# A change to a kernel

A Trainium2 kernel in raw Bass. Each change is traced through the code before it is run; then its result is given, and at the end why.

## The inputs

From the reference program:

~~~python
kernel_name = 'mk_audio_tower_d1_tok_audfeat256_r4_9af0e5'
~~~

The reference program's inputs, by name, type and shape:

~~~text
x: float32 [128, 125, 64]
L0_tok_w: float32 [5, 1, 64]
L0_tok_b: float32 [64]
L0_tok_gamma: float32 [64]
L0_tok_beta: float32 [64]
L0_tok_alpha: float32 [64]
L0_attn_A_log: float32 [16]
L0_attn_D_param: float32 [64]
L0_attn_scale: float32 [64]
L0_attn_W_dt: float32 [64, 64]
L0_attn_b_dt: float32 [64]
L0_attn_W_B: float32 [16, 64]
L0_attn_b_B: float32 [16]
L0_attn_W_C: float32 [16, 64]
L0_attn_b_C: float32 [16]
L0_ffn_Wr: float32 [64, 64]
L0_ffn_br: float32 [64]
L0_ffn_W1: float32 [64, 64, 128]
L0_ffn_b1: float32 [64, 128]
L0_ffn_W2: float32 [64, 128, 64]
L0_ffn_b2: float32 [64, 64]
~~~

## The kernel

This version passes the check below. Parts that the changes do not touch are left out, as marked.

~~~python
from contextlib import ExitStack
import concourse.bass as bass
from concourse import mybir
F32 = mybir.dt.float32
I32 = mybir.dt.int32
U32 = mybir.dt.uint32
ALU = mybir.AluOpType
ACT = mybir.ActivationFunctionType
ET = mybir.EngineType
AX_X = mybir.AxisListType.X
P = 128
T_IN = 125
C = 64
TAPS = 5
L = 63
GL = 7
NG = L // GL
CHUNKS = 3
GPC = NG // CHUNKS
CL = GL * GPC
SL = 16
NSL = -(-L // SL)
PL = 8
NPL = -(-L // PL)
PUT = 3
N = 16
S = L + 1
DC = 16
NDC = C // DC
U = DC * S
BANK = 512
E = 64
HID = 128
TOK = P * L
ROW = 68
TILES = L + E - 1
PAIRS = TILES // 2
# ... lines 38 to 44 stand in the diff
DT_RESTART = 1e18
NPROJ = C + 2 * N
H_CR, HCP_CR, ADD_CR, G_CR, H2_CR = 4, 2, 2, 1, 1
RING = 4
WRING = 7
YRING = 4
WROW = HID + C + 1
OUT = 3 * C
CQ = -(-L // 8)
# ... lines 54 to 59 stand in the diff
    return k + 1 - dve_upto(k)
class Chain:
    def __init__(self, eng, sem, at=0):
        self.eng, self.sem, self.at = eng, sem, at
    def link(self, ins):
        ins.then_inc(self.sem, 1)
        self.at = self.at + 1
        self.eng.wait_ge(self.sem, self.at)
def build(nc, x, w, b, gamma, beta, alpha, A_log, D_param, scale, W_dt, b_dt, W_B, b_B, W_C, b_C,
          Wr, br, W1, b1, W2, b2, out):
# ... lines 70 to 72 left out
    with ExitStack() as ctx:
        def sb(name, shape, dt=F32):
            return ctx.enter_context(nc.sbuf_tensor(name, shape, dt))
        def sem(name):
            return ctx.enter_context(nc.semaphore(name))
        XPAIRS = L + 2
        x_w1 = sb("x_w1", [P, XPAIRS * P])
        hg = sb("hg", [P, L, C])
        xp1 = sb("xp1", [P, L, ROW])
        dt_t = sb("dt_t", [P, C * S])
        xt = sb("xt", [P, XPAIRS * P])
        us_lg = sb("us_lg", [P, C * S])
        bc = sb("bc", [P, 2 * N, S])
        w_ring = sb("w_ring", [P, 4, U])
        hh_ring = sb("hh_ring", [P, 5, U])
        ident = sb("ident", [P, P])
        ident2 = sb("ident2", [P, C])
        ones = sb("ones", [P, P])
        tri = sb("tri", [P, P])
        wconv = sb("wconv", [P, 3, C])
        wcol = sb("wcol", [P, 3])
# ... lines 94 to 100 stand in the diff
        eps = sb("eps", [P, 3])
        stats = sb("stats", [P, NG, 6])
        gn = sb("gn", [P, 5])
        pad_rows = sb("pad_rows", [P, 2 * UNIT * C])
        mx = sb("mx", [P, L, 8])
        mi = sb("mi", [P, L, 8], U32)
# ... lines 107 to 113 stand in the diff
        lsm = sb("lsm", [P, 7, L])
        gate2 = sb("gate2", [P, L])
        row_i = sb("row_i", [P, 4, L], I32)
        slot_i = sb("slot_i", [P, 2, L], I32)
        tile_no_i = sb("tile_no_i", [P, 1], I32)
        tile_no = sb("tile_no", [P, 1])
# ... lines 120 to 122 left out
        uT = xt[0:C + 1, 0:3 * GL * P].rearrange("p (k n) -> p k n", k=3)
        dt = dt_t[:, :]
        up = xt[:, C * S:2 * C * S]
        us3 = us_lg[:, :].rearrange("p (d s) -> p d s", s=S)
        logits = us_lg[:, 0:L * E].rearrange("p (l e) -> p l e", e=E)
        hh_flat = hh_ring[:, :, :].rearrange("p k n -> p (k n)")
        gtmp = hh_flat[:, 0:2 * SL * C].rearrange("p (k l d) -> p k l d", k=2, d=C)
        h_gamma = xt[:, 0:L * C].rearrange("p (l d) -> p l d", d=C)
# ... lines 131 to 143 stand in the diff
        w_in = x_w1[:, 0:o].rearrange("p (k t n) -> p k t n", k=WRING, n=WROW)
        rows_in = x_w1[:, o:o + RING * UNIT * P].rearrange("p (k q n) -> p k q n", k=RING, n=P)
        o += RING * UNIT * P
        xT_e = x_w1[:, o:o + 2 * P].rearrange("p (k n) -> p k n", k=2)
        o += 2 * P
        hT_e = x_w1[:, o:o + 4 * P].rearrange("p (k t n) -> p k t n", k=2, n=P)
        o += 4 * P
        y_e = x_w1[:, o:o + YRING * 2 * C].rearrange("p (k t d) -> p k t d", k=YRING, d=C)
        y1 = xt[:, 0:L * C].rearrange("p (l d) -> p l d", d=C)
        y2 = xt[:, L * C:2 * L * C].rearrange("p (l d) -> p l d", d=C)
        ps = ctx.enter_context(nc.psum_tensor("ps", [P, 8, BANK], F32))
        def banks(a, n):
            return ps[:, a:a + n, :].rearrange("p k n -> p (k n)")
        s_x = [sem(f"s_x{g}") for g in range(NG)]
# ... lines 158 to 162 left out
        s_moew = sem("s_moew")
        s_pack = sem("s_pack")
        s_padw = sem("s_padw")
        s_zero = sem("s_zero")
# ... lines 167 to 176 left out
        s_dve = sem("s_dve")
# ... lines 178 to 190 left out
        s_uTc = sem("s_uTc")
# ... lines 192 to 205 left out
        s_b = sem("s_b")
        s_h = sem("s_h")
        s_hcv = sem("s_hcv")
        s_hcp = sem("s_hcp")
        s_skip = sem("s_skip")
        s_add = sem("s_add")
# ... lines 212 to 217 stand in the diff
        s_stat = sem("s_stat")
        s_std = sem("s_std")
        s_nmr = sem("s_nmr")
        s_ln2 = sem("s_ln2")
        s_cnt = sem("s_cnt")
        s_tot = sem("s_tot")
# ... lines 224 to 227 left out
        s_slot = sem("s_slot")
        s_disp = [sem(f"s_disp{k}") for k in range(2)]
# ... lines 230 to 239 left out
        s_yl = [[sem(f"s_yl{k}_{g}") for g in range(NG)] for k in range(2)]
# ... lines 241 to 252 left out
        def settle(eng):
            eng.sem_inc(s_settled, 1)
# ... lines 255 to 260 left out
        def _(sp):
            flat = x.rearrange("b t c -> b (t c)")
            cut = [0] + [min((2 * GL * (g + 1) + 2), T_IN) for g in range(NG - 1)] + [T_IN]
            sp.dma_start(wcol[0:C, 0:1], w[4, 0, :].rearrange("(c a) -> c a", a=1)).then_inc(s_wcol, 16)
            for g in range(NG):
                a, z = cut[g] * C, cut[g + 1] * C
                sp.dma_start(x_w1[:, P + a:P + z], flat[:, a:z]).then_inc(s_x[g], 16)
            for v in range(2):
                half = slice(v * C, (v + 1) * C)
                sp.dma_start(wst[0:C, half], W_dt).then_inc(s_wproj, 16)
                sp.dma_start(wst[C:C + N, half], W_B).then_inc(s_wproj, 16)
                sp.dma_start(wst[C + N:NPROJ, half], W_C).then_inc(s_wproj, 16)
            for g in range(NG):
                sp.wait_ge(s_x[g], 16)
                sp.sem_inc(s_xready, 1)
            sp.wait_ge(s_pool, 5)
            for k in range(2):
                sp.dma_start(sorted_rows[k].rearrange("(p j t) r -> p j (t r)", p=P, t=2 * UNIT),
                             pad_rows[:, :].unsqueeze(1).broadcast_to([P, UNITS, 2 * UNIT * C])
                             ).then_inc(s_padw, 16)
            for k in range(2):
# ... lines 282 to 289 stand in the diff
            sp.dma_start(packed[:, :, HID + C:WROW], b1.unsqueeze(2), allow_slow_non_contiguous=True).then_inc(s_pack, 16)
            sp.wait_ge(s_zero, 7)
            for t in range(2):
                sp.dma_start(b2w[t * C:(t + 1) * C, t * C:(t + 1) * C], b2).then_inc(s_b2, 16)
            def load_weights(h, q, es):
                n = h * PAIRS + q
                if n >= WRING:
                    sp.wait_ge(s_yb, n - WRING + 1)
                for t in range(2):
                    sp.dma_start(w_in[:, n % WRING, t, :], packed[bass.ds(es[t], 1), :, :].rearrange("a p n -> (a p) n")
                                 ).then_inc(s_win[n % WRING], 16)
            def load_rows(h, u):
                n = h * UNITS + u
                if n >= RING:
                    g, v = (n - RING) // UNITS, (n - RING) % UNITS
                    sp.wait_ge(s_rT, g * PAIRS + min(UNIT * (v + 1), PAIRS))
# ... lines 306 to 308 left out
            sp.wait_ge(s_pack, 16 * 4)
            sp.wait_ge(s_xT, NG)
            u = 0
            for n in range(2 * PAIRS):
                h, q = n // PAIRS, n % PAIRS
                ahead = min(n - WRING + 2 + 2 * UNIT, 2 * PAIRS - 1)
                while n >= WRING and u <= unit_of(ahead) and (u < UNITS or n >= PAIRS):
                    if u % UNITS == 0:
                        sp.wait_ge(s_disp[u // UNITS], 16 * L)
                    load_rows(u // UNITS, u % UNITS)
                    u = u + 1
                if q == 0:
                    sp.wait_ge(s_tei, h + 1)
# ... lines 322 to 325 left out
            for g in range(NG):
                sp.wait_ge(s_fin, g + 1)
                sp.dma_start(out[:, g * GL:(g + 1) * GL, :], hg[:, g * GL:(g + 1) * GL, :]
                             ).then_inc(s_out, 16)
            sp.wait_ge(s_out, 16 * NG)
        @block.gpsimd
        def _(pool):
# ... lines 333 to 345 left out
            pool.iota(iota_e_i[:, :], [[1, E]], base=0, channel_multiplier=0).then_inc(s_consts, 1)
            pool.iota(tile_no_i[:, :], [[P, 1]], base=0, channel_multiplier=1).then_inc(s_consts, 1)
            pool.memset(us3[:, :, 0:1], 0.0).then_inc(s_consts, 1)
            pool.wait_ge(s_vecs, 16 * 6)
            for g in range(NG):
                span = slice(GL * g, GL * (g + 1))
# ... lines 352 to 359 left out
            for n in range(NSL):
                m = slab(n)
                pool.wait_ge(s_ln, min(2 * n + 2, NPL))
# ... lines 363 to 366 left out
            def make_w(c, k):
                if k == 0:
                    pool.wait_ge(s_up, c + 1)
                pool.wait_ge(s_h, c * N + k + 1)
                settle(pool)
                pool.tensor_tensor(w_ring[:, k % 4, :].rearrange("p (d s) -> p d s", s=S),
                                   up3[:, bass.ds(c * DC, DC), :],
                                   bc[:, k:k + 1, :].broadcast_to([P, DC, S]), ALU.mult).then_inc(s_w, 1)
            def chunk(c, last):
                for k in range(N):
# ... lines 377 to 380 left out
                    if not (last and k == N - 1):
                        pool.wait_ge(s_h, c * N + k + 1 + H_CR)
                        pool.wait_ge(s_add, c * (N + 1) + k + ADD_CR)
                        pool.tensor_tensor(hc_buf(k), h_buf(k),
                                           bc[:, N + k:N + k + 1, :].broadcast_to([P, DC, S]),
                                           ALU.mult).then_inc(s_hcp, 1)
            pool.wait_ge(s_bdiv, 1)
            make_w(0, 0)
            pool.wait_ge(s_up, 2)
            make_w(0, 1)
            pool.wait_ge(s_up, NDC)
# ... lines 392 to 408 stand in the diff
                for l in range(L):
                    pool.indirect_dma_start(
                        out=y[:, l, :], out_offset=None, in_=expert_out[k],
                        in_offset=bass.IndirectOffsetOnAxis(ap=slot_i[:, k, l:l + 1], axis=0)
                    ).then_inc(s_yl[k][l // GL], 16)
        @block.tensor
        def _(pe):
            def x_transposes(g, k):
                pe.wait_ge(s_xready, g + 1)
                t = banks(2 * k, 2)
                for j in range(GL):
                    last = pe.transpose(t[:, j * P:(j + 1) * P],
                                        x_w1[:, (GL * g + 1 + j) * P:(GL * g + 2 + j) * P], ident[:, :])
                last.then_inc(s_xT, 1)
            def conv(g, k):
                o = ps[:, 6 + [0, 1, 0][k], :]
                for j in range(GL + 2):
                    lo, hi = max(j - 2, 0), min(j, GL - 1)
                    m = lo - (j - 2)
                    last = pe.matmul(o[:, lo * C:(hi + 1) * C], xt[:, (GL * g + j) * P:(GL * g + j + 1) * P],
                                     wconv[:, m:m + hi - lo + 1, :],
                                     start=(j == 0), stop=(j == GL + 1), skip_group_check=True)
                last.then_inc(s_conv, 1)
            pe.wait_ge(s_ident, 1)
            pe.wait_ge(s_zero, 4)
# ... lines 434 to 436 left out
            for g in range(NG):
# ... lines 438 to 442 left out
                pe.wait_ge(s_xTc, min(g + 2, NG))
# ... lines 444 to 447 left out
            pe.transpose(ps[:, 0, 0:NPROJ], wst[:, :], ident[0:NPROJ, 0:NPROJ]).then_inc(s_wT, 1)
            pe.wait_ge(s_wcat, 2)
            pe.wait_ge(s_zero, 6)
            pe.wait_ge(s_y, NG)
            def project(g):
                pe.wait_ge(s_uTc, g + 1)
                if g >= 2:
                    pe.wait_ge(s_projc, g - 1)
                for j in range(PL // 2):
                    a = NPROJ * 2 * (j % 2)
                    last = pe.matmul(ps[:, 4 + 2 * (g % 2) + j // 2, a:a + 2 * NPROJ], uP[:, g % PUT, j * P:(j + 1) * P],
                                     wcat[:, :], start=True, stop=True)
                last.then_inc(s_proj, 1)
            for g in range(NPL):
                pe.wait_ge(s_ln, g + 1)
                if g >= 2:
                    pe.wait_ge(s_uTc, g - 1)
                for j in range(PL // 2):
                    a = (PL * g + 2 * j) * C
                    last = pe.transpose(ps[:, g % 2, j * P:(j + 1) * P], xn_flat[:, a:a + P], ident[:, :])
                last.then_inc(s_uT, 1)
# ... lines 469 to 471 left out
            pe.wait_ge(s_up, NDC)
            def ssm_sums(c, last):
                pe.wait_ge(s_h2, c + H2_CR)
                half = DC // 2
                for k in range(-1, N):
                    if k < 0:
                        pe.wait_ge(s_skip, DC * (c + 1))
                    elif last and k == N - 1:
                        pe.wait_ge(s_hcv, 1)
                    else:
                        pe.wait_ge(s_hcp, c * N + k + 1 + HCP_CR)
                    buf = 4 if k < 0 else 2 + k % 2
                    for i in range(2):
                        ins = pe.matmul(ps[:, i, :], ident[:, :], hh_ring[:, buf, i * BANK:(i + 1) * BANK],
                                        start=(k < 0), stop=(k == N - 1), skip_group_check=True)
                    ins.then_inc(s_add, 1)
                    if k < 0:
                        for i in range(2):
                            pe.matmul(ps[:, i, :].rearrange("p (d s) -> p d s", s=S)[:, :, 1:S], ident[:, :],
                                      hg[:, :, bass.ds(c * DC + i * half, half)].rearrange("p l d -> p d l"),
                                      start=False, stop=False, skip_group_check=True)
# ... lines 493 to 525 stand in the diff
            def rows_T(n):
                u = unit_of(n)
                if n % PAIRS % UNIT == 0:
                    pe.wait_ge(s_rows[u % RING], 16 * (u // RING + 1))
                pe.transpose(ps[:, n % 2, 0:P], rows_in[:, u % RING, n % PAIRS % UNIT, :], ident[:, :]).then_inc(s_rT, 1)
            def hidden(n):
                pe.wait_ge(s_win[n % WRING], 32 * (n // WRING + 1))
                pe.wait_ge(s_rTc, n + 1)
                for t in range(2):
                    last = pe.matmul(ps[:, 2 + 2 * (n % 2) + t, 0:P], w_in[t * C:(t + 1) * C, n % WRING, t, 0:HID],
                                     xT_e[t * C:(t + 1) * C, n % 2, :], start=True, stop=True)
                last.then_inc(s_hid, 1)
            def outputs(n):
# ... lines 539 to 542 left out
                for t in range(2):
                    last = pe.matmul(ps[:, 6 + n % 2, t * OUT:(t + 1) * OUT], hT_e[:, n % 2, t, :],
                                     w_in[:, n % WRING, t, 0:OUT], start=True, stop=True)
                last.then_inc(s_yps, 1)
# ... lines 547 to 557 left out
            def bias_of(q):
# ... lines 559 to 561 left out
                for j in range(4):
                    last = pe.matmul(ps[:, 4 + q % 2, j * P:(j + 1) * P], cT[:, q % 2, j * P:(j + 1) * P], b2w[:, :],
                                     start=True, stop=True)
                last.then_inc(s_cb, 1)
            for q in range(CQ):
# ... lines 567 to 569 left out
                for j in range(4):
                    last = pe.transpose(ps[:, q % 2, j * P:(j + 1) * P],
                                        comb[0][:, 8 * q + 2 * j:8 * q + 2 * j + 2, :].rearrange("p l e -> p (l e)"), ident[:, :])
                last.then_inc(s_cT, 1)
# ... lines 574 to 577 left out
        def _(act):
# ... lines 579 to 608 left out
            def normalise(g):
                act.wait_ge(s_nm, PL * g // SL + 1)
                for l in range(PL * g, min(PL * (g + 1), L)):
                    last = act.activation(xn[:, l, :], hg[:, l, :], ACT.Identity, scale=lsm[:, 5, l:l + 1],
# ... lines 613 to 645 left out
            for c, (t, d) in enumerate(parts):
                act.activation(r0[c], t, ACT.Exp, scale=-1.0).then_inc(s_r0, 1)
            act.wait_ge(s_acols, 4)
            def sum_out(c):
                act.wait_ge(s_add, (c + 1) * (N + 1) + ADD_CR)
                settle(act)
                act.activation(hg[:, :, bass.ds(c * DC, DC)].rearrange("p l d -> p d l"),
                               banks(0, 2).rearrange("p (d s) -> p d s", s=S)[:, :, 1:S], ACT.Copy
                               ).then_inc(s_h2, 1)
# ... lines 655 to 661 left out
            def exps(c, behind):
                for k in range(N):
                    d = dt[:, bass.ds(c * U, U)]
                    act.wait_ge(s_g, c * N + k + G_CR)
# ... lines 666 to 668 left out
                    act.activation(banks(6, 2), d, ACT.Tanh, scale=a_exp[:, 2, k:k + 1]).then_inc(s_th, 1)
                    act.wait_ge(s_h, c * N + k - 1 + H_CR)
# ... lines 671 to 673 left out
                    act.activation(banks(2 + 2 * (k % 2), 2), d, ACT.Exp, scale=a_exp[:, 1, k:k + 1]
                                   ).then_inc(s_dA, 1)
                    if k == 2 and behind:
                        sum_out(c - 1)
                    if k == 4 and c + 1 < NDC:
                        act.wait_ge(s_add, c * (N + 1) + 1 + ADD_CR)
                    if 4 <= k < 4 + DC // 2 and c + 1 < NDC:
                        skip(c + 1, 2 * (k - 4))
# ... lines 682 to 722 stand in the diff
                act.wait_ge(s_rT, n + 1)
                act.activation(xT_e[:, n % 2, :], ps[:, n % 2, 0:P], ACT.Copy).then_inc(s_rTc, 1)
            def relu_A(n):
                act.wait_ge(s_hid, n + 1)
                if n >= 2:
                    act.wait_ge(s_yps, n - 1)
                act.activation(hT_e[:, n % 2, 0, :], ps[:, 2 + 2 * (n % 2), 0:P], ACT.Relu,
# ... lines 730 to 747 left out
            for q in range(CQ):
# ... lines 749 to 751 left out
                act.activation(cT[:, q % 2, :], ps[:, q % 2, :], ACT.Copy).then_inc(s_cTc, 1)
        @block.vector
        def _(dve):
            ch = Chain(dve, s_dve)
            dve.memset(x_w1[:, 0:P], 0.0).then_inc(s_zero, 1)
            dve.memset(xt[:, 0:P], 0.0).then_inc(s_zero, 1)
# ... lines 758 to 764 stand in the diff
                dve.sem_inc(s, n)
            dve.memset(wcol[C:P, 0:1], 0.0).then_inc(s_dve, 1)
            dve.memset(eps[:, 0:1], EPS_GN).then_inc(s_dve, 1)
            dve.memset(eps[:, 1:2], EPS_LN).then_inc(s_dve, 1)
            dve.memset(eps[:, 2:3], 1.0).then_inc(s_dve, 1)
            dve.memset(dt.rearrange("p (d s) -> p d s", s=S)[:, :, 0:1], DT_RESTART).then_inc(s_dve, 1)
            dve.memset(bc[:, :, 0:1], 0.0).then_inc(s_dve, 1)
            ch.at = 6
            ch.link(dve.memset(xn[:, L, :], 0.0))
# ... lines 774 to 780 left out
            with dve.Fori(0, CHUNKS) as c:
                for k in range(GPC):
# ... lines 783 to 785 left out
                    dve.tensor_tensor(y, ps[:, 6 + [0, 1, 0][k], 0:GL * C].rearrange("p (l d) -> p l d", d=C),
                                      vecs[:, 0:1, :].broadcast_to([P, GL, C]), ALU.add).then_inc(s_y, 1)
                    dve.wait_ge(s_y, g + 1)
                    dve.bn_stats(stats[:, bass.ds(g, 1), :].rearrange("p a s -> p (a s)"),
                                 y.rearrange("p l d -> p (l d)")).then_inc(s_dve, 1)
            ch.at = 8 + NG
            dve.wait_ge(s_dve, ch.at)
# ... lines 793 to 796 left out
            dve.tensor_scalar(ps[:, 2, C:2 * C], vecs[:, 3, :], -1.0, None, ALU.add).then_inc(s_dve, 1)
# ... lines 798 to 801 left out
            dve.wait_ge(s_hgamma, NG)
            def group_norm(n):
# ... lines 804 to 809 left out
                dve.scalar_tensor_tensor(out=t, in0=h, scalar=0.0, in1=alpha_1.broadcast_to([P, w, C]),
                                         op0=ALU.min, op1=ALU.mult).then_inc(s_neg, 1)
# ... lines 812 to 826 left out
            def factors(n):
# ... lines 828 to 830 left out
                dve.scalar_tensor_tensor(out=lsm[:, 6, m], in0=lsm[:, 0, m], scalar=-0.5, in1=lsm[:, 5, m],
                                         op0=ALU.mult, op1=ALU.mult).then_inc(s_nm, 1)
            def projected(g):
# ... lines 834 to 836 left out
                for i, (k0, k1, w) in enumerate(cuts):
                    a = 1 + PL * g + 4 * k0
                    span = slice(a, a + (k1 - k0) * w)
                    bias = b_proj[:, :].unsqueeze(2).unsqueeze(3).broadcast_to([P, NPROJ, k1 - k0, w])
                    dve.tensor_tensor(dt3[:, :, span].rearrange("p n (k m) -> p n k m", m=w), t[:, 0:C, k0:k1, 0:w],
                                      bias[:, 0:C], ALU.add).then_inc(s_dve, 1)
                    ch.at = ch.at + 1
                    last = dve.tensor_tensor(bc[:, :, span].rearrange("p n (k m) -> p n k m", m=w), t[:, C:NPROJ, k0:k1, 0:w],
                                             bias[:, C:NPROJ], ALU.add)
                    if i + 1 < len(cuts):
                        last.then_inc(s_dve, 1)
                        ch.at = ch.at + 1
                last.then_inc(s_projc, 1)
            def magnitudes(n):
                m = slab(n)
                dve.wait_ge(s_dve, ch.at)
# ... lines 853 to 873 left out
            dve.wait_ge(s_projc, NPL)
            dve.wait_ge(s_acols, 1)
            dve.tensor_scalar(a_exp[:, 1, :], a_exp[:, 0, :], -1.0, None, ALU.mult).then_inc(s_acols, 1)
            dve.tensor_scalar(a_exp[:, 2, :], a_exp[:, 0, :], -0.5, None, ALU.mult).then_inc(s_acols, 1)
            dve.reciprocal(a_exp[:, 3, :], a_exp[:, 0, :]).then_inc(s_acols, 1)
            dve.wait_ge(s_acols, 4)
# ... lines 880 to 886 stand in the diff
                ch.link(dve.scalar_tensor_tensor(out=d, in0=d, scalar=0.0, in1=t, op0=ALU.max, op1=ALU.add))
                dve.tensor_scalar(d, d, DT_MIN, None, ALU.max).then_inc(s_dt, 1)
            dve.wait_ge(s_dt, NDC)
            for c, (t, d, v, u) in enumerate(parts):
                r = banks(6 - 2 * c, 2)
                dve.wait_ge(s_r0, c + 1)
                ch.link(dve.tensor_tensor(t, d, r, ALU.mult))
                ch.link(dve.scalar_tensor_tensor(out=r, in0=t, scalar=-2.0, in1=r, op0=ALU.add, op1=ALU.mult))
                dve.tensor_tensor(v, r, u, ALU.mult).then_inc(s_up, 1)
            def times_tanh(i, k):
# ... lines 897 to 899 left out
                dve.tensor_tensor(wv, banks(6, 2), wv, ALU.mult).then_inc(s_g, 1)
            def times_c(c, k):
                dve.wait_ge(s_h, c * N + k + 1 + H_CR)
                dve.wait_ge(s_add, c * (N + 1) + k + ADD_CR)
                dve.tensor_tensor(hc_buf(k), h_buf(k), bc[:, N + k:N + k + 1, :].broadcast_to([P, DC, S]),
                                  ALU.mult).then_inc(s_hcv, 1)
            def ssm_chunk(c, last):
                for k in range(N):
# ... lines 908 to 914 left out
                    if k + 1 < N or not last:
                        times_tanh(i + 1, k + 1)
                    dve.wait_ge(s_hcp, c * N + k - 1 + HCP_CR)
                    dve.wait_ge(s_b, i + 1)
                    dve.tensor_tensor_scan(hh_ring[:, k % 2, :], dA, wv, 0.0, ALU.mult, ALU.add
                                           ).then_inc(s_h, 1)
                if last:
                    times_c(c, N - 1)
            times_tanh(0, 0)
# ... lines 924 to 937 stand in the diff
                ch.at = ch.at + 2
                ch.link(dve.tensor_tensor(lsm[:, 1, span], even, odd, ALU.subtract))
                ch.link(dve.scalar_tensor_tensor(out=lsm[:, 1, span], in0=lsm[:, 1, span], scalar=C / 4.0,
# ... lines 941 to 986 stand in the diff
                dve.tensor_scalar(i[:, 1], i[:, 0], 7, 2 * UNIT - 1, ALU.logical_shift_right, ALU.bitwise_and
                                  ).then_inc(s_dve, 1)
                dve.tensor_scalar(i[:, 2], i[:, 0], P - 1, 3, ALU.bitwise_and, ALU.logical_shift_left
                                  ).then_inc(s_dve, 1)
                dve.tensor_scalar(i[:, 3], i[:, 0], 10, 10, ALU.logical_shift_right, ALU.logical_shift_left
                                  ).then_inc(s_dve, 1)
                ch.at = ch.at + 3
                dve.wait_ge(s_dve, ch.at)
# ... lines 995 to 1010 stand in the diff
                                          ALU.logical_shift_right))
                ch.link(dve.tensor_copy(tiles, small_i[:, :]))
                ch.link(dve.tensor_tensor_scan(ends, tiles, zero, 0.0, ALU.add, ALU.add))
                ch.link(dve.tensor_tensor(before, ends, tiles, ALU.subtract))
# ... lines 1015 to 1046 stand in the diff
            ch.link(dve.tensor_scalar(top[:, 4, :], top[:, 1, :], 1.0, None, ALU.add))
            ch.link(dve.reciprocal(top[:, 5, :], top[:, 4, :]))
            ch.link(dve.tensor_tensor(gate2[:, :], top[:, 1, :], top[:, 5, :], ALU.mult))
            def relu_B(n):
                dve.wait_ge(s_hid, n + 1)
                dve.tensor_scalar(hT_e[:, n % 2, 1, :], ps[:, 3 + 2 * (n % 2), 0:P],
                                  w_in[:, n % WRING, 1, HID + C:WROW], 0.0, ALU.add, ALU.max
# ... lines 1054 to 1067 left out
            for k in range(2):
                dve.memset(comb[k][:, L, :], 0.0).then_inc(s_dve, 1)
                ch.at = ch.at + 1
                for l in range(L):
                    last = dve.tensor_scalar(comb[k][:, l, :], iota_e[:, :], top[:, 2 + k, l:l + 1], gates[k][:, l:l + 1],
                                             ALU.is_equal, ALU.mult)
                    last.then_inc(s_dve, 1)
                ch.at = ch.at + L
            dve.wait_ge(s_dve, ch.at)
            for q in range(CQ):
                span = slice(8 * q, 8 * (q + 1))
                dve.tensor_tensor(comb[0][:, span, :], comb[0][:, span, :], comb[1][:, span, :], ALU.add
                                  ).then_inc(s_comb, 1)
            def gate_rows(k, g):
                span = slice(GL * g, GL * (g + 1))
# ... lines 1083 to 1089 left out
            for q in range(CQ):
# ... lines 1091 to 1094 left out
                dve.sem_inc(s_cbc, 1)
# ... lines 1096 to 1116 left out
~~~

## The check

Each version is built for the chip and then run in the instruction-level simulator with its race detector on. The run must end, and the outputs must be finite and agree with the reference within bounds. A version can fail by a data race, a semaphore race, a deadlock, NaN or inf, wrong values, a read of memory that it has not written, or a refusal by the build. The simulator fills memory that was never written with NaN and refuses most reads of bytes that still belong to an earlier tile.

## Change 1, to the kernel above

~~~diff
--- before.py
+++ after.py
@@ -38,7 +38,12 @@
 UNIT = 4
 UNITS = -(-PAIRS // UNIT)
 UROWS = 2 * UNIT * P
-CUTS = (0, 1, 4, NG)
+QG = 8
+NQ = -(-L // QG)
+QCUTS = (0, 1, 4, NQ)
+PARTS = ((0, 8), (8, 24), (24, 40), (40, L))
+RUNS = ((0, 32), (32, 56), (56, L))
+QN = 3
 EPS_GN = 0.001
 EPS_LN = 1e-05
 DT_MIN = 1e-19
@@ -54,6 +59,12 @@
 IDS = 32
 def slab(n):
     return slice(SL * n, min(SL * (n + 1), L))
+def span_of(g):
+    return slice(QG * g, min(QG * (g + 1), L))
+def part_of(g):
+    return [QG * g < z for a, z in PARTS].index(True)
+def run_of(g):
+    return [QG * g < z for a, z in RUNS].index(True)
 def unit_of(n):
     return (n // PAIRS) * UNITS + (n % PAIRS) // UNIT
 def pool_upto(k):
@@ -94,7 +105,8 @@
         wst = sb("wst", [NPROJ, 2 * C])
         wcat = sb("wcat", [P, 2 * NPROJ])
         b_proj = sb("b_proj", [P, NPROJ])
-        wr = sb("wr", [C + 1, P])
+        wr = sb("wr", [P, P])
+        br_b = sb("br_b", [P, E])
         vecs = sb("vecs", [P, 6, C])
         a_log = sb("a_log", [P, N])
         a_exp = sb("a_exp", [P, 4, N])
@@ -107,7 +119,7 @@
         top = sb("top", [P, 7, L])
         iota_e = sb("iota_e", [P, E])
         iota_e_i = sb("iota_e_i", [P, E], I32)
-        seg = sb("seg", [P, 3, CHUNKS, E])
+        seg = sb("seg", [P, 2, len(RUNS), E])
         small = sb("small", [P, 7, E])
         small_i = sb("small_i", [P, E], I32)
         lstat = sb("lstat", [P, L, 6])
@@ -131,13 +143,15 @@
         xn_flat = xp1[:, :, :].rearrange("p l r -> p (l r)")
         xn = xn_flat[:, 0:(L + 1) * C].rearrange("p (l d) -> p l d", d=C)
         uP = x_w1[:, 0:PUT * PL // 2 * P].rearrange("p (k n) -> p k n", k=PUT)
-        mask = [v.rearrange("p (c e l) -> p c e l", c=CHUNKS, l=CL)
-                for v in (hh_flat[:, 0:E * L], xt[:, C * S:C * S + E * L])]
+        def runs(v):
+            return [v[:, E * a:E * z].rearrange("p (e l) -> p e l", e=E) for a, z in RUNS]
+        mask = [runs(v) for v in (hh_flat[:, 0:E * L], xt[:, C * S:C * S + E * L])]
         w_flat = w_ring[:, :, :].rearrange("p k n -> p (k n)")
         tmp = w_flat
         tmp3 = tmp.rearrange("p (d s) -> p d s", s=S)
         dt3 = dt.rearrange("p (d s) -> p d s", s=S)
-        rank = [v.rearrange("p (c e l) -> p c e l", c=CHUNKS, l=CL) for v in (w_flat[:, 0:E * L], xt[:, 0:E * L])]
+        rank = [runs(v) for v in (w_flat[:, 0:E * L], xt[:, 0:E * L])]
+        nT = xt[:, 0:3 * BANK].rearrange("p (k n) -> p k n", k=3)
         comb = [v.rearrange("p (l e) -> p l e", e=E) for v in (us_lg[:, 0:(L + 1) * E], hh_flat[:, 0:(L + 1) * E])]
         cT = w_flat[:, 0:2 * BANK].rearrange("p (k n) -> p k n", k=2)
         o = WRING * 2 * WROW
@@ -212,6 +226,8 @@
         s_h2 = sem("s_h2")
         s_lg = sem("s_lg")
         s_lgc = sem("s_lgc")
+        s_lgr = sem("s_lgr")
+        s_ln2q = sem("s_ln2q")
         s_ediff = sem("s_ediff")
         s_eexp = sem("s_eexp")
         s_gate = sem("s_gate")
@@ -282,8 +298,10 @@
                 sp.dma_start(expert_out[k].rearrange("(u p t) d -> u p t d", p=P, t=2 * UNIT)[UNITS - 1, :, TILES % (2 * UNIT):, :],
                              pad_rows[:, 0:(2 * UNIT - TILES % (2 * UNIT)) * C].rearrange("p (t d) -> p t d", d=C)
                              ).then_inc(s_padw, 16)
-            sp.dma_start(wr[0:C, 0:E], Wr).then_inc(s_moew, 16)
-            sp.dma_start(wr[C:C + 1, 0:E], br.rearrange("(a e) -> a e", a=1)).then_inc(s_moew, 16)
+            sp.wait_ge(s_zero, 6)
+            for t in range(2):
+                sp.dma_start(wr[t * C:(t + 1) * C, t * E:(t + 1) * E], Wr).then_inc(s_moew, 16)
+            sp.dma_start(br_b[:, :], br.rearrange("(a e) -> a e", a=1).broadcast_to([P, E])).then_inc(s_moew, 16)
             for s in range(2):
                 sp.dma_start(packed[:, s * C:(s + 1) * C, 0:HID], W1).then_inc(s_pack, 16)
             sp.dma_start(packed[:, :, HID:HID + C], W2).then_inc(s_pack, 16)
@@ -392,17 +410,31 @@
             with pool.Fori(0, NDC - 1) as c:
                 chunk(c, False)
             chunk(NDC - 1, True)
+            pool.wait_ge(s_moew, 16 * 3)
+            def normalise2(g):
+                m = slice(span_of(g).stop - QN, span_of(g).stop)
+                scale, shift = (lsm[:, i, m].unsqueeze(2).broadcast_to([P, QN, C]) for i in (5, 6))
+                pool.wait_ge(s_nmr, part_of(g) + 1)
+                ch.link(pool.tensor_tensor(xn[:, m, :], hg[:, m, :], scale, ALU.mult))
+                pool.tensor_tensor(xn[:, m, :], xn[:, m, :], shift, ALU.add).then_inc(s_ln2q, 1)
+            def add_bias(g):
+                v = logits[:, span_of(g), :]
+                pool.wait_ge(s_lgr, g + 1)
+                pool.tensor_tensor(v, v, br_b[:, :].unsqueeze(1).broadcast_to([P, v.shape[1], E]), ALU.add
+                                   ).then_inc(s_lgc, 1)
+            normalise2(0)
+            for g in range(1, NQ):
+                normalise2(g)
+                add_bias(g - 1)
+            add_bias(NQ - 1)
             pool.wait_ge(s_padw, 64)
             for k in range(2):
                 for l in range(L):
-                    if l % GL == 0:
-                        if k == 0:
-                            pool.wait_ge(s_ln2, l // GL + 1)
-                    if l % GL == 0 and l // GL in CUTS:
-                        pool.wait_ge(s_slot, (len(CUTS) - 1) * k + 1 + CUTS.index(l // GL))
+                    if l % QG == 0 and l // QG in QCUTS:
+                        pool.wait_ge(s_slot, (len(QCUTS) - 1) * k + 1 + QCUTS.index(l // QG))
                     pool.indirect_dma_start(
                         out=sorted_rows[k], out_offset=bass.IndirectOffsetOnAxis(ap=slot_i[:, k, l:l + 1], axis=0),
-                        in_=xp1[:, l, 0:C], in_offset=None).then_inc(s_disp[k], 16)
+                        in_=xn[:, l, :], in_offset=None).then_inc(s_disp[k], 16)
             for k, y in enumerate((y1, y2)):
                 for j in range(YRING):
                     pool.wait_ge(s_st[j], 16 * (((k + 1) * PAIRS + YRING - 1 - j) // YRING))
@@ -493,33 +525,39 @@
             with pe.Fori(0, NDC - 1) as c:
                 ssm_sums(c, False)
             ssm_sums(NDC - 1, True)
-            pe.wait_ge(s_moew, 16 * 2)
-            pe.wait_ge(s_h2, NDC + H2_CR)
+            pe.wait_ge(s_moew, 16 * 3)
+            pe.wait_ge(s_h2, NDC - 1 + len(PARTS) + H2_CR)
             def logits_of(g):
                 pe.wait_ge(s_uTc, NPL + g + 1)
                 if g >= 2:
-                    pe.wait_ge(s_lgc, g - 1)
-                t = banks(4 + 2 * (g % 2), 2)
-                for j in range(GL):
-                    last = pe.matmul(t[:, j * P:(j + 1) * P], uT[:, g % GPC, j * P:(j + 1) * P], wr[:, :],
+                    pe.wait_ge(s_lgr, g - 1)
+                for j in range(QG // 2):
+                    last = pe.matmul(ps[:, 4 + g % 2, j * P:(j + 1) * P], nT[:, g % 3, j * P:(j + 1) * P], wr[:, :],
                                      start=True, stop=True)
                 last.then_inc(s_lg, 1)
-            for g in range(NG):
+            for g in range(NQ):
                 pe.wait_ge(s_ln2, g + 1)
+                pe.wait_ge(s_ln2q, g + 1)
                 if g >= 2:
                     pe.wait_ge(s_uTc, NPL + g - 1)
-                t = banks(2 * (g % 2), 2)
-                for j in range(GL):
-                    last = pe.transpose(t[0:C + 1, j * P:(j + 1) * P], xp1[:, g * GL + j, 0:C + 1], ident[:, :])
+                for j in range(QG // 2):
+                    l = QG * g + 2 * j
+                    last = pe.transpose(ps[:, g % 2, j * P:(j + 1) * P], xn[:, l:l + 2, :].rearrange("p l d -> p (l d)"),
+                                        ident[:, :])
                 last.then_inc(s_uT, 1)
                 if g > 0:
                     logits_of(g - 1)
-            logits_of(NG - 1)
+            logits_of(NQ - 1)
+            pe.wait_ge(s_uTc, NPL + NQ)
             for k in range(2):
-                pe.wait_ge(s_cnt, k + 1)
-                pe.wait_ge(s_uTc, NPL + NG)
-                pe.matmul(ps[:, 0, 0:E], ones[:, :], small[:, 0, :], start=True, stop=True).then_inc(s_tot, 1)
-                pe.matmul(ps[:, 1, 0:E], tri[:, :], small[:, 0, :], start=True, stop=True).then_inc(s_tot, 1)
+                for c in range(len(RUNS)):
+                    first, last = c == 0, c == len(RUNS) - 1
+                    pe.wait_ge(s_cnt, len(RUNS) * k + c + 1)
+                    one = pe.matmul(ps[:, 0, 0:E], ones[:, :], seg[:, 0, c, :], start=first, stop=last)
+                    two = pe.matmul(ps[:, 1, 0:E], tri[:, :], seg[:, 0, c, :], start=first, stop=last)
+                    if last:
+                        one.then_inc(s_tot, 1)
+                        two.then_inc(s_tot, 1)
                 pe.wait_ge(s_te, k + 1)
                 pe.transpose(ps[0:1, 2, 0:P], tile_e[:, k:k + 1], ident[:, :]).then_inc(s_teT, 1)
             pe.wait_ge(s_tei, 2)
@@ -682,41 +720,47 @@
                         skip(c + 1, 2 * (k - 4) + 1)
             for c in range(NDC):
                 exps(c, c > 0)
-            sum_out(NDC - 1)
+            act.wait_ge(s_add, NDC * (N + 1) + ADD_CR)
+            for a, z in PARTS:
+                act.activation(hg[:, a:z, (NDC - 1) * DC:C].rearrange("p l d -> p d l"),
+                               banks(0, 2).rearrange("p (d s) -> p d s", s=S)[:, :, 1 + a:1 + z], ACT.Copy
+                               ).then_inc(s_h2, 1)
             def std(c):
-                span = slice(CL * c, CL * (c + 1))
+                span = slice(*PARTS[c])
                 act.wait_ge(s_stat, c + 1)
                 act.activation(lsm[:, 4, span], lsm[:, 3, span], ACT.Sqrt, scale=1.0 / C, bias=eps[:, 1:2]
                                ).then_inc(s_std, 1)
             def norm(g):
-                act.wait_ge(s_nmr, g // GPC + 1)
-                for l in range(GL * g, GL * (g + 1)):
-                    last = act.activation(xp1[:, l, 0:C], hg[:, l, :], ACT.Identity, scale=lsm[:, 5, l:l + 1],
+                act.wait_ge(s_nmr, part_of(g) + 1)
+                for l in range(QG * g, span_of(g).stop - QN):
+                    last = act.activation(xn[:, l, :], hg[:, l, :], ACT.Identity, scale=lsm[:, 5, l:l + 1],
                                           bias=lsm[:, 6, l:l + 1])
                 last.then_inc(s_ln2, 1)
-            def uT2_copy(g):
+            def nT_copy(g):
                 act.wait_ge(s_uT, NPL + g + 1)
-                if g >= GPC:
-                    act.wait_ge(s_lg, g - GPC + 1)
-                act.activation(uT[:, g % GPC, :], banks(2 * (g % 2), 2)[0:C + 1, 0:GL * P], ACT.Copy
-                               ).then_inc(s_uTc, 1)
+                if g >= 3:
+                    act.wait_ge(s_lg, g - 2)
+                act.activation(nT[:, g % 3, :], ps[:, g % 2, :], ACT.Copy).then_inc(s_uTc, 1)
             def logits_copy(g):
+                n = span_of(g).stop - QG * g
                 act.wait_ge(s_lg, g + 1)
-                act.activation(logits[:, GL * g:GL * (g + 1), :],
-                               banks(4 + 2 * (g % 2), 2)[:, 0:GL * P].rearrange("p (l n) -> p l n", n=P)[:, :, 0:E],
-                               ACT.Copy
-                               ).then_inc(s_lgc, 1)
+                act.activation(logits[:, span_of(g), :], ps[:, 4 + g % 2, 0:n * E].rearrange("p (l e) -> p l e", e=E),
+                               ACT.Copy).then_inc(s_lgr, 1)
             std(0)
             norm(0)
-            for g in range(NG + 1):
-                if g % GPC == 0 and g // GPC + 1 < CHUNKS:
-                    std(g // GPC + 1)
-                if g + 1 < NG:
-                    norm(g + 1)
-                if g < NG:
-                    uT2_copy(g)
-                if g > 0:
-                    logits_copy(g - 1)
+            std(1)
+            nT_copy(0)
+            logits_copy(0)
+            norm(1)
+            std(2)
+            nT_copy(1)
+            for g in range(2, NQ):
+                norm(g)
+                if g == 3:
+                    std(3)
+                logits_copy(g - 1)
+                nT_copy(g)
+            logits_copy(NQ - 1)
             act.wait_ge(s_ediff, 1)
             act.activation(top[:, 1, :], top[:, 0, :], ACT.Exp).then_inc(s_eexp, 1)
             def xT_copy(n):
@@ -758,7 +802,7 @@
             dve.memset(xt[:, (L + 1) * P:(L + 2) * P], 0.0).then_inc(s_zero, 1)
             dve.memset(x_w1[:, P + T_IN * C:(L + 2) * P], 0.0).then_inc(s_zero, 1)
             dve.memset(wcat[:, :], 0.0).then_inc(s_zero, 1)
-            dve.memset(wr[:, E:P], 0.0).then_inc(s_zero, 1)
+            dve.memset(wr[:, :], 0.0).then_inc(s_zero, 1)
             dve.memset(b2w[:, :], 0.0).then_inc(s_zero, 1)
             for s, n in ((s_h, H_CR), (s_hcp, HCP_CR), (s_g, G_CR), (s_h2, H2_CR),
                          (s_add, ADD_CR)):
@@ -880,7 +924,6 @@
             dve.tensor_tensor(bc[:, 0:N, :], bc[:, 0:N, :], a_exp[:, 3, :].unsqueeze(2).broadcast_to([P, N, S]),
                               ALU.mult).then_inc(s_bdiv, 1)
             dve.wait_ge(s_us, NSL)
-            ch.link(dve.memset(xp1[:, :, C:C + 1], 1.0))
             parts = [[v[:, c * U:(c + 1) * U] for v in (tmp, dt, up, us_lg)] for c in range(NDC)]
             for c, (t, d, v, u) in enumerate(parts):
                 dve.wait_ge(s_lnp, c + 1)
@@ -924,14 +967,17 @@
             with dve.Fori(0, NDC - 1) as c:
                 ssm_chunk(c, False)
             ssm_chunk(NDC - 1, True)
-            dve.wait_ge(s_h2, NDC + H2_CR)
             dve.wait_ge(s_consts, 3)
+            iota_p, zero_p = ps[:, 6, 0:E], ps[:, 6, E:E + 1]
+            base_p = ps[:, 3, 0:len(RUNS) * E].rearrange("p (c e) -> p c e", e=E)
             def stats_of(c):
-                for l in range(CL * c, CL * (c + 1)):
+                a, z = PARTS[c]
+                dve.wait_ge(s_h2, NDC - 1 + c + 1 + H2_CR)
+                for l in range(a, z):
                     dve.bn_stats(lstat[:, l, :], hg[:, l, :]).then_inc(s_dve, 1)
-                ch.at = ch.at + CL
+                ch.at = ch.at + z - a
                 dve.wait_ge(s_dve, ch.at)
-                span = slice(CL * c, CL * (c + 1))
+                span = slice(a, z)
                 even, odd = lstat[:, span, 1], lstat[:, span, 4]
                 dve.tensor_tensor(lsm[:, 0, span], even, odd, ALU.add).then_inc(s_dve, 1)
                 dve.tensor_tensor(lsm[:, 2, span], lstat[:, span, 2], lstat[:, span, 5], ALU.add).then_inc(s_dve, 1)
@@ -941,46 +987,54 @@
                                                  in1=lsm[:, 1, span], op0=ALU.mult, op1=ALU.mult))
                 dve.tensor_tensor(lsm[:, 3, span], lsm[:, 1, span], lsm[:, 2, span], ALU.add).then_inc(s_stat, 1)
             def scales_of(c):
-                span = slice(CL * c, CL * (c + 1))
+                span = slice(*PARTS[c])
                 dve.wait_ge(s_std, c + 1)
                 ch.link(dve.reciprocal(lsm[:, 5, span], lsm[:, 4, span]))
                 dve.scalar_tensor_tensor(out=lsm[:, 6, span], in0=lsm[:, 0, span], scalar=-0.5, in1=lsm[:, 5, span],
                                          op0=ALU.mult, op1=ALU.mult).then_inc(s_nmr, 1)
-            stats_of(0)
-            for c in range(CHUNKS):
-                if c + 1 < CHUNKS:
-                    stats_of(c + 1)
-                scales_of(c)
             dve.tensor_copy(iota_e[:, :], iota_e_i[:, :]).then_inc(s_dve, 1)
             dve.tensor_copy(tile_no[:, :], tile_no_i[:, :]).then_inc(s_dve, 1)
             ch.at = ch.at + 2
+            stats_of(0)
+            ch.link(dve.tensor_copy(iota_p, iota_e[:, :]))
+            ch.link(dve.memset(zero_p, 0.0))
+            scales_of(0)
+            stats_of(1)
+            scales_of(1)
+            stats_of(2)
+            cnt, base = (seg[:, i] for i in range(2))
+            tot01, tiles, ends, before, zero, under = (small[:, i, :] for i in range(6))
+            ch.link(dve.memset(zero, 0.0))
             def rank_of(k, c):
-                span = slice(CL * c, CL * (c + 1))
-                ch.link(dve.tensor_copy(top[:, 2 + k, span], mi[:, span, k]))
-                m = mask[k][:, c]
-                flat = m.rearrange("p e l -> p (e l)")
-                iota, other = (iota_e[:, :], flat) if k == 0 else (iota_p, zero_p.broadcast_to([P, E * CL]))
-                ch.link(dve.tensor_tensor(m, iota.unsqueeze(2).broadcast_to([P, E, CL]),
-                                          top[:, 2 + k:3 + k, span].broadcast_to([P, E, CL]), ALU.is_equal))
-                ch.link(dve.tensor_tensor_scan(rank[k][:, c].rearrange("p e l -> p (e l)"), flat, other, 0.0,
-                                               ALU.add, ALU.max if k == 0 else ALU.add))
-            def choose(c):
-                for g in range(GPC * c, GPC * (c + 1)):
-                    dve.wait_ge(s_lgc, g + 1)
-                    for l in range(GL * g, GL * (g + 1)):
-                        dve.max(mx[:, l, :], logits[:, l, :]).then_inc(s_dve, 1)
-                    ch.at = ch.at + GL
-                    dve.wait_ge(s_dve, ch.at)
-                    for l in range(GL * g, GL * (g + 1)):
-                        dve.max_index(mi[:, l, :], mx[:, l, :], logits[:, l, :]).then_inc(s_dve, 1)
-                    ch.at = ch.at + GL
+                a, z = RUNS[c]
+                n = z - a
+                ch.link(dve.tensor_copy(top[:, 2 + k, a:z], mi[:, a:z, k]))
+                m, r = mask[k][c], rank[k][c]
+                ch.link(dve.tensor_tensor(m, iota_p.unsqueeze(2).broadcast_to([P, E, n]),
+                                          top[:, 2 + k:3 + k, a:z].broadcast_to([P, E, n]), ALU.is_equal))
+                ch.link(dve.tensor_tensor_scan(r.rearrange("p e l -> p (e l)"), m.rearrange("p e l -> p (e l)"),
+                                               zero_p.broadcast_to([P, E * n]), 0.0, ALU.add, ALU.add))
+                dve.tensor_copy(cnt[:, c, 0:1], r[:, 0:1, n - 1]).then_inc(s_dve, 1)
+                dve.tensor_tensor(cnt[:, c, 1:E], r[:, 1:E, n - 1], r[:, 0:E - 1, n - 1], ALU.subtract).then_inc(s_dve, 1)
+                ch.at = ch.at + 2
                 dve.wait_ge(s_dve, ch.at)
-                rank_of(0, c)
-            upto, cnt, base = (seg[:, i] for i in range(3))
-            tot, tot01, tiles, ends, before, zero, under = (small[:, i, :] for i in range(7))
-            ch.link(dve.memset(zero, 0.0))
-            iota_p, zero_p = ps[:, 6, 0:E], ps[:, 6, E:E + 1]
-            base_p = ps[:, 3, 0:CHUNKS * E].rearrange("p (c e) -> p c e", e=E)
+                dve.sem_inc(s_cnt, 1)
+                ch.link(dve.tensor_tensor(base[:, c], cnt[:, c], r[:, :, n - 1], ALU.subtract))
+                if c > 0:
+                    ch.link(dve.tensor_tensor(base[:, c], base[:, c], cnt[:, 0] if c == 1 else tot01, ALU.add))
+                if c == 1:
+                    ch.link(dve.tensor_tensor(tot01, cnt[:, 0], cnt[:, 1], ALU.add))
+            def choose(g):
+                v = span_of(g)
+                dve.wait_ge(s_lgc, g + 1)
+                for l in range(v.start, v.stop):
+                    dve.max(mx[:, l, :], logits[:, l, :]).then_inc(s_dve, 1)
+                ch.at = ch.at + v.stop - v.start
+                dve.wait_ge(s_dve, ch.at)
+                for l in range(v.start, v.stop):
+                    dve.max_index(mi[:, l, :], mx[:, l, :], logits[:, l, :]).then_inc(s_dve, 1)
+                ch.at = ch.at + v.stop - v.start
+                dve.wait_ge(s_dve, ch.at)
             def rows_of(k, a, z):
                 i = row_i[:, :, a:z]
                 ch.link(dve.tensor_copy(i[:, 0], top[:, 6, a:z]))
@@ -995,16 +1049,6 @@
                 ch.link(dve.tensor_tensor(i[:, 1], i[:, 1], i[:, 2], ALU.bitwise_or))
                 dve.tensor_tensor(slot_i[:, k, a:z], i[:, 1], i[:, 3], ALU.bitwise_or).then_inc(s_slot, 1)
             def place(k):
-                ch.link(dve.tensor_copy(upto, rank[k][:, :, :, CL - 1]))
-                dve.tensor_copy(cnt[:, :, 0:1], upto[:, :, 0:1]).then_inc(s_dve, 1)
-                ch.at = ch.at + 1
-                ch.link(dve.tensor_tensor(cnt[:, :, 1:E], upto[:, :, 1:E], upto[:, :, 0:E - 1], ALU.subtract))
-                ch.link(dve.tensor_tensor(tot01, cnt[:, 0], cnt[:, 1], ALU.add))
-                dve.tensor_tensor(tot, tot01, cnt[:, 2], ALU.add).then_inc(s_cnt, 1)
-                ch.link(dve.tensor_tensor(base, cnt, upto, ALU.subtract))
-                dve.tensor_tensor(base[:, 1], base[:, 1], cnt[:, 0], ALU.add).then_inc(s_dve, 1)
-                dve.tensor_tensor(base[:, 2], base[:, 2], tot01, ALU.add).then_inc(s_dve, 1)
-                ch.at = ch.at + 2
                 dve.wait_ge(s_tot, 2 * k + 2)
                 ch.link(dve.tensor_scalar(small_i[:, :], ps[:, 0, 0:E], float(P - 1), None, ALU.add))
                 ch.link(dve.tensor_scalar(small_i[:, :], small_i[:, :], P.bit_length() - 1, None,
@@ -1015,32 +1059,38 @@
                 ch.link(dve.scalar_tensor_tensor(out=before, in0=before, scalar=float(P), in1=ps[:, 1, 0:E],
                                                  op0=ALU.mult, op1=ALU.add))
                 ch.link(dve.scalar_tensor_tensor(out=base_p, in0=base, scalar=-1.0,
-                                                 in1=before.unsqueeze(1).broadcast_to([P, CHUNKS, E]),
+                                                 in1=before.unsqueeze(1).broadcast_to([P, len(RUNS), E]),
                                                  op0=ALU.add, op1=ALU.add))
-                for g in range(NG):
-                    c, a = g // GPC, GL * (g % GPC)
-                    m = mask[k][:, c, :, a:a + GL]
-                    span = slice(GL * g, GL * (g + 1))
-                    r = ps[:, 4 + g % 2, 0:E * GL].rearrange("p (e l) -> p e l", l=GL)
-                    ch.link(dve.tensor_tensor(r, base_p[:, c].unsqueeze(2).broadcast_to([P, E, GL]),
-                                              rank[k][:, c, :, a:a + GL], ALU.add))
+                for g in range(NQ):
+                    v = span_of(g)
+                    c, n = run_of(g), v.stop - v.start
+                    a = v.start - RUNS[c][0]
+                    m = mask[k][c][:, :, a:a + n]
+                    r = ps[:, 4 + g % 2, 0:E * n].rearrange("p (e l) -> p e l", l=n)
+                    ch.link(dve.tensor_tensor(r, base_p[:, c].unsqueeze(2).broadcast_to([P, E, n]),
+                                              rank[k][c][:, :, a:a + n], ALU.add))
                     ch.link(dve.tensor_tensor(m, r, m, ALU.mult))
-                    ch.link(dve.tensor_reduce(top[:, 6, span], m.rearrange("p e l -> p l e"), AX_X, ALU.add))
-                    if g + 1 in CUTS[1:]:
-                        rows_of(k, GL * CUTS[CUTS.index(g + 1) - 1], GL * (g + 1))
+                    ch.link(dve.tensor_reduce(top[:, 6, v], m.rearrange("p e l -> p l e"), AX_X, ALU.add))
+                    if g + 1 in QCUTS:
+                        rows_of(k, QG * QCUTS[QCUTS.index(g + 1) - 1], v.stop)
                 ch.link(dve.tensor_scalar(under, ends, tile_no[:, 0:1], None, ALU.is_le))
                 dve.tensor_reduce(tile_e[:, k:k + 1], under, AX_X, ALU.add).then_inc(s_te, 1)
                 dve.wait_ge(s_teT, k + 1)
                 dve.tensor_scalar(te[:, k * P:(k + 1) * P], ps[0:1, 2, 0:P], float(E - 1), None, ALU.min
                                   ).then_inc(s_tei, 1)
-                dve.wait_ge(s_slot, (len(CUTS) - 1) * (k + 1))
-            for c in range(CHUNKS):
-                choose(c)
-            ch.link(dve.tensor_copy(iota_p, iota_e[:, :]))
-            ch.link(dve.memset(zero_p, 0.0))
+                dve.wait_ge(s_slot, (len(QCUTS) - 1) * (k + 1))
+            for g in range(NQ):
+                choose(g)
+                if g == 0:
+                    scales_of(2)
+                    stats_of(3)
+                if g == 1:
+                    scales_of(3)
+                if span_of(g).stop == RUNS[run_of(g)][1]:
+                    rank_of(0, run_of(g))
             place(0)
             dve.tensor_tensor(top[:, 0, :], mx[:, :, 1], mx[:, :, 0], ALU.subtract).then_inc(s_ediff, 1)
-            for c in range(CHUNKS):
+            for c in range(len(RUNS)):
                 rank_of(1, c)
             place(1)
             dve.wait_ge(s_eexp, 1)
~~~

### Trace

1. The hunks, in order.
   - Constants: `QG=8`, `NQ=8`, `QCUTS=(0,1,4,8)`, `PARTS`, `RUNS`, `QN=3`, with helpers `span_of`, `part_of`, `run_of`.
   - SBUF: `wr` becomes [128,128], `br_b` [128,64] is new, and `seg` shrinks to [P,2,3,E].
   - Views: `mask` and `rank` become per-run lists, and `nT` covers xt[0:1536].
   - Semaphores: `s_lgr` and `s_ln2q` are new.
   - SP: two block-diagonal loads of Wr and a broadcast of br, all on `s_moew`, after `s_zero` 6.
   - Pool: `normalise2`, `add_bias`, and dispatch from `xn`.
   - PE: logits by token pairs in banks 0/1 and 4/5; counts accumulated over runs in banks 0 and 1.
   - ACT: the last `sum_out` in four parts, then a new order of `std`, `norm`, `nT_copy`, `logits_copy`.
   - DVE: the whole `wr` zeroed, the ones column removed, statistics by part, early `iota_p`/`zero_p` in bank 6, `rank_of` with counts, and a new main loop.

2. Helpers. `span_of(7)` is 56..63, seven tokens. `part_of` gives 0,1,1,2,2,3,3,3 for g=0..7. `run_of` gives 0,0,0,0,1,1,1,2. Run widths are 32, 24 and 7, which sum to 63. `E*a:E*z` tiles 0..4032 without overlap.

3. Does the weight load race with its memset? The memsets on `s_zero` are x_w1 head, xt head, xt tail, x_w1 tail, wcat, wr, b2w, so wr is the sixth. `sp.wait_ge(s_zero, 6)` covers it provided they complete in issue order; the Trainium skill describes the Vector queue as strict FIFO. The two Wr blocks land at [0:64,0:64] and [64:128,64:128]. Three DMAs give 48, which is what PE and Pool wait for (`16 * 3`).

4. The split `sum_out`. `s_h2` starts at credit 1 and three full chunks bring it to 4. The parts bring it to 5, 6, 7, 8. `stats_of(c)` waits for `NDC - 1 + c + 1 + H2_CR` = 5+c. PE waits for 4-1+4+1 = 8, so no transpose writes bank 0 while ACT still reads it. Each part writes hg rows a:z only, disjoint from the rows that earlier statistics read. This closes.

5. Bank 6 for `iota_p`. The last tanh values there were read by `times_tanh` on DVE, whose increments of `s_g` DVE waits for in `ssm_chunk`. The new logits use `4 + g % 2`, banks 4 and 5 only, so the early write is not overwritten. MoE outputs in banks 6 and 7 come after `pe.wait_ge(s_tei, 2)`, past `rank_of(1, c)`. This closes.

6. Pool's operands are `xn`, `hg`, `lsm`, `logits`, `br_b`, all SBUF, so the ban on PSUM for GpSimd is respected. `normalise2` handles the last three tokens of a span and ACT the first five (four at g=7), with no shared row. The Pool `ch` would be created in omitted lines.

7. First trips on DVE: `stats_of(0)` raises `s_stat` to 1, then `scales_of(0)` waits for `s_std` 1. ACT: `std(0)` gives it, `norm(0)` passes on `s_nmr` 1 and raises `s_ln2` to 1. DVE continues with `stats_of(1)` (`s_stat` 2), ACT's `std(1)` answers, `scales_of(1)` brings `s_nmr` to 2, and `stats_of(2)` brings `s_stat` to 3. DVE then stands in `choose(0)` at `dve.wait_ge(s_lgc, g + 1)` = 1.

8. Pool in the same period: `normalise2(0)` raises `s_ln2q` to 1. Then `normalise2(1)` passes on `s_nmr` 2 and raises it to 2. Next `add_bias(0)` waits for `s_lgr` 1.

9. PE at g=0: `s_ln2` 1 and `s_ln2q` 1 are met, four transposes go to bank 0, and `s_uT` becomes NPL+1. The branch `if g > 0:` is false, so no logits are issued. At g=1 PE waits at `pe.wait_ge(s_ln2, g + 1)`, value 2.

10. Who raises `s_ln2` to 2? Only `last.then_inc(s_ln2, 1)` in `norm`, once per call, so `norm(1)` must run. ACT's printed order after `std(1)` is `nT_copy(0)`, `logits_copy(0)`, `norm(1)`. `nT_copy(0)` passes on `s_uT` NPL+1. `logits_copy(0)` executes `act.wait_ge(s_lg, g + 1)`, value 1.

11. Who raises `s_lg` to 1? Only `logits_of(0)`. Its first call is `logits_of(g - 1)` in PE's trip g=1, after that trip's `s_ln2` wait and its transposes. So PE needs `norm(1)` before `logits_of(0)`, while ACT needs `logits_of(0)` before `norm(1)`.

12. Could a credit break the cycle? The `sem_inc` list covers `s_h`, `s_hcp`, `s_g`, `s_h2`, `s_add`; neither `s_ln2` nor `s_lg` is in it. The old code waited for `s_ln2` g+1 and `s_lg` g+1 from a zero base. Its ACT loop issued `norm(1)` before `uT2_copy(0)` and `logits_copy(0)` only after `norm(2)`, so one group of lead existed. The new prologue removes that lead for group 0. ACT is a strict FIFO by the Trainium skill's ScalarE/VectorE queue rule, and the wait stands in ACT's stream, so `norm(1)` cannot pass it.

13. The other engines cannot release it. Pool needs `s_lgr` 1 from the blocked `logits_copy(0)`, and DVE needs `s_lgc` 1 from Pool. `normalise2(1)` helps only `s_ln2q`. SP later waits on values that follow `s_tei`, never reached.

14. The remaining places, briefly. Counts: `s_cnt` is raised three times per k, matched by `len(RUNS) * k + c + 1`. PE opens with `start=first` in separate banks 0 and 1, so neither group clears the other's bits. `QCUTS` gives three `s_slot` increments per k, at g+1 = 1, 4, 8, and Pool waits for 3k+1, 3k+2, 3k+3. `nT` has three slots and ACT waits for `s_lg` g-2 before reuse. No fault is found here, and all but the first uses of these lie beyond the stall.

15. Weighing. The cycle ACT `logits_copy(0)` → PE `logits_of(0)` → `s_ln2` 2 → ACT `norm(1)` holds on every schedule and comes at the first group. Nothing traced before it races or breaks an operand rule. The forecast is a deadlock.

Verdict before the run: it deadlocks (chance of passing: 3 in 100).

### Result

The version deadlocked.

~~~text
DeadlockException: Deadlock detected!
simulate(): machine quiescent with 41 timeline(s) still parked — deadlock:
  core 0 I-137: parked on SemWait { wait: SyncWait { sync_type: semaphore, id: 180, ant_name: Some("s_tei"), wait_mode: sem_ge_imm, wait_value: Some(1), wait_reg: None }, receive_overhead_ns: 0 }
  core 0 I-2458: parked on SemWait { wait: SyncWait { sync_type: semaphore, id: 166, ant_name: Some("s_lgr"), wait_mode: sem_ge_imm, wait_value: Some(1), wait_reg: None }, receive_overhead_ns: 35 }
  core 0 I-3717: parked on SemWait { wait: SyncWait { sync_type: semaphore, id: 174, ant_name: Some("s_ln2"), wait_mode: sem_ge_imm, wait_value: Some(2), wait_reg: None }, receive_overhead_ns: 12 }
[cut]
~~~

## Trying a fix

Steps 10 and 11 found this fault: I-3717 is PE waiting for `s_ln2` 2, owed by `norm(1)`, and I-2458 is Pool waiting for `s_lgr` 1, owed by `logits_copy(0)`. A repair must issue `norm(1)` ahead of that copy, as the loop already does for later groups.

~~~diff
--- before.py
+++ after.py
@@ -751,6 +751,6 @@
             std(1)
             nT_copy(0)
+            norm(1)
             logits_copy(0)
-            norm(1)
             std(2)
             nT_copy(1)
~~~

`norm(1)` needs `s_nmr` 2, which DVE reaches before `choose(0)`. Pool raises `s_ln2q` to 2 before `add_bias(0)`, so PE's trip 1 reaches `logits_of(0)`. Later, `norm(3)` needs `scales_of(2)` after `choose(0)`, and `norm(5)` needs `scales_of(3)` after `choose(1)`; both logits copies precede them. No count changes. The remaining risk is a race or wrong value in the routing code, which the stall hid; the printed lines show none. Chance of passing: 87 in 100.

The patched version passed the check.

The pass confirms that `norm(1)` ahead of `logits_copy(0)` removes the deadlock; the patched version was not run on a chip. The try says that a repair must issue `norm(1)` ahead of the copy; that holds only while the Tensor loop stays as printed, since issuing `logits_of(0)` before the wait for `s_ln2` 2 would break the cycle too. The patch cures the fault with two lines swapped and no wait or count changed. It gives up only the copy of group 0 ahead of `norm(1)`, an order that could never complete with the Tensor loop as printed. The rest of the change stays.

## Why change 1 failed

The deciding rule comes from the code: each of two engines had a wait whose increment stood behind the other's wait. The Trainium skill's page "PSUM — Partial Sum Buffer" makes the ScalarE queue strict FIFO, so the cycle would hang a chip too (not run). Before the change, the Activation loop issued `norm(g + 1)` and `uT2_copy(g)` before `logits_copy(g - 1)`, which kept every copy behind what its logits needed.

The trace in hindsight. The forecast was right, and step 11 decided it.

Step 14 says "all but the first uses of these lie beyond the stall". This holds only for `nT`, whose slot 0 is filled by `nT_copy(0)`. The first `s_cnt` increment follows `choose(3)`, and the first `s_slot` increment of this stage comes in `place(0)`; both lie beyond the stall too. The finding does not depend on it.

Step 6 left the Pool `ch` to omitted lines. The patched version's pass settles for the simulator that the changed code after the stall runs correctly.

To carry over. When a software-pipelined prologue is reordered on one engine, write out the first two groups' waits and increments beside the partner engine's loop, and check for every group that no wait for its result stands before an increment that the partner needs before it can issue that result.
